# A change to a kernel

A Trainium2 kernel in Tile. Each change is traced through the code before it is run; then its result is given, and at the end why.

## The inputs

From the reference program:

~~~python
kernel_name = 'mk_decoder_preln_d1_seqx_r8_2b5367'
~~~

The reference program's inputs, by name, type and shape:

~~~text
x: float32 [16, 64, 512]
ctx_4096: float32 [16, 64, 512]
mask_1x1xSxS2_ff0: float32 [1, 1, 64, 64]
L0_xattn_Wq: float32 [4096, 512]
L0_xattn_Wk: float32 [1024, 512]
L0_xattn_Wv: float32 [1024, 512]
L0_xattn_Wo: float32 [512, 4096]
L0_xattn_q_norm_w: float32 [128]
L0_xattn_k_norm_w: float32 [128]
L0_ffn_gate_w: float32 [16, 512]
L0_ffn_bias: float32 [16]
L0_ffn_Wg: float32 [16, 256, 512]
L0_ffn_Wu: float32 [16, 256, 512]
L0_ffn_Wd: float32 [16, 512, 256]
L0_ffn_Sg: float32 [256, 512]
L0_ffn_Su: float32 [256, 512]
L0_ffn_Sd: float32 [512, 256]
~~~

## The kernel

This version passes the check below.

~~~python
from contextlib import ExitStack
import concourse.bass as bass
import concourse.tile as tile
from concourse import mybir
from concourse._compat import with_exitstack
from concourse.masks import make_identity, make_upper_triangular
F32 = mybir.dt.float32
I32 = mybir.dt.int32
AF = mybir.ActivationFunctionType
ALU = mybir.AluOpType
AX = mybir.AxisListType
P = 128
N, C, L = 16, 64, 512
NT = N * C // P
DC = L // P
KVH, GRP, HD = 8, 4, 128
E, FI = 16, 256
TOPK = 4
LH = L // 2
LE = 8
GE = 4
EPS = 1e-5
RB = NT
NB = 47
SURE = 32
WB = 4
ROUND = float(3 << 22)
@with_exitstack
def decoder_layer(
    ctx: ExitStack,
    tc: tile.TileContext,
    x: bass.AP,
    ctxt: bass.AP,
    mask: bass.AP,
    wq: bass.AP,
    wk: bass.AP,
    wv: bass.AP,
    wo: bass.AP,
    qw: bass.AP,
    kw: bass.AP,
    gate: bass.AP,
    bias: bass.AP,
    wg: bass.AP,
    wu: bass.AP,
    wd: bass.AP,
    sg: bass.AP,
    su: bass.AP,
    sd: bass.AP,
    halves: bass.AP,
    blocks: bass.AP,
    before: bass.AP,
    out: bass.AP,
):
    nc = tc.nc
    V, S, T, G = nc.vector, nc.scalar, nc.tensor, nc.gpsimd
    const = ctx.enter_context(tc.tile_pool(name="const", bufs=1))
    keep = ctx.enter_context(tc.tile_pool(name="keep", bufs=1))
    small = ctx.enter_context(tc.tile_pool(name="small", bufs=4))
    wqp = ctx.enter_context(tc.tile_pool(name="wqp", bufs=2))
    heads = ExitStack()
    kvp = heads.enter_context(tc.tile_pool(name="kvp", bufs=1))
    psum = ctx.enter_context(tc.tile_pool(name="psum", bufs=3, space=bass.MemoryType.PSUM))
    def bank(tag, bufs):
        return psum.tile([P, 512], F32, tag=tag, name=tag, bufs=bufs)
    def mm_bank():
        return bank("mm", 2)
    def tr_bank():
        return bank("tr", 2)
    def sc_bank():
        return bank("sc", 4)
    xnT = keep.tile([P, DC, NT * P], F32, tag="xnT", name="xnT")
    acc = keep.tile([P, NT, L], F32, tag="acc", name="acc")
    kT = kvp.tile([P, KVH, NT * P], F32, tag="kT", name="kT")
    v = kvp.tile([P, NT, KVH * HD], F32, tag="v", name="v")
    dram = ctx.enter_context(tc.tile_pool(name="dram", bufs=1, space=bass.MemoryType.DRAM))
    rows_d = dram.tile([NT * P + P, L], F32, tag="rows", name="rows_d")
    p1 = ExitStack()
    one = p1.enter_context(tc.tile_pool(name="one", bufs=1))
    two = p1.enter_context(tc.tile_pool(name="two", bufs=2))
    xs = one.tile([P, N, LH], F32, tag="xs", name="xs")
    xf = one.tile([P, N * LH], F32, tag="xn", name="xf")
    xn = xf.rearrange("p (n l) -> p n l", n=N)
    xg = xf.rearrange("p (g n e) -> p g n e", n=N, e=LE)
    wk_sb = one.tile([P, DC, KVH * HD], F32, tag="wk", name="wk_sb")
    wv_sb = one.tile([P, DC, KVH * HD], F32, tag="wv", name="wv_sb")
    ctx_tiles = {}
    def load_ctx(i):
        ct = two.tile([P, DC, P], F32, tag="ctx", name="ct")
        nc.sync.dma_start(ct, ctxt[i])
        ctx_tiles[i] = ct
    load_ctx(0)
    for h in range(2):
        cols = slice(h * 512, (h + 1) * 512)
        nc.sync.dma_start(wk_sb[:, :, cols], wk[:, :, cols])
    for q in range(4):
        for h in range(2):
            S.dma_start(
                xs[h * C : (h + 1) * C, 4 * q : 4 * q + 4, :],
                x[4 * q : 4 * q + 4, :, h * LH : (h + 1) * LH].rearrange("n c l -> c n l"),
            )
    load_ctx(1)
    for h in range(2):
        cols = slice(h * 512, (h + 1) * 512)
        nc.sync.dma_start(wv_sb[:, :, cols], wv[:, :, cols])
    ident = const.tile([P, P], F32, tag="ident", name="ident")
    make_identity(nc, ident)
    halves_sb = const.tile([P, P], F32, tag="halves", name="halves_sb")
    G.dma_start(halves_sb, halves)
    blocks_sb = const.tile([P, P], F32, tag="blocks", name="blocks_sb")
    G.dma_start(blocks_sb, blocks)
    before_sb = const.tile([P, E, E], F32, tag="before", name="before_sb")
    G.dma_start(before_sb, before.partition_broadcast(P))
    mask_sb = const.tile([P, C], F32, tag="mask", name="mask_sb")
    for h in range(2):
        G.dma_start(mask_sb[h * C : (h + 1) * C, :], mask)
    qw_sb = const.tile([P, 1], F32, tag="qw", name="qw_sb")
    G.dma_start(qw_sb, qw)
    kw_sb = const.tile([P, 1], F32, tag="kw", name="kw_sb")
    G.dma_start(kw_sb, kw)
    kqw_sb = const.tile([P, 1], F32, tag="kqw", name="kqw_sb")
    V.tensor_mul(kqw_sb, kw_sb, qw_sb)
    gate_sb = const.tile([P, DC, E], F32, tag="gate", name="gate_sb")
    G.dma_start(gate_sb, gate)
    bias_sb = const.tile([P, E], F32, tag="bias", name="bias_sb")
    G.dma_start(bias_sb, bias.partition_broadcast(P))
    eps_sb = const.tile([P, 1], F32, tag="eps", name="eps_sb")
    V.memset(eps_sb, EPS)
    heps_sb = const.tile([P, 1], F32, tag="heps", name="heps_sb")
    V.memset(heps_sb, HD * EPS)
    wq_tiles = {}
    def load_wq(g):
        w = wqp.tile([P, DC, GRP * HD], F32, tag="wq", name="wq_sb")
        nc.sync.dma_start(w, wq[g])
        wq_tiles[g] = w
    def split_norm(dst_of, src):
        st = small.tile([P, N, 6], F32, tag="st", name="st", bufs=1)
        mv = small.tile([P, N, 2], F32, tag="mv", name="mv", bufs=1)
        for n in range(N):
            V.bn_stats(st[:, n, :], src[:, n, :])
            V.bn_aggr(mv[:, n, :], st[:, n, :])
        mh = small.tile([P, N], F32, tag="mh", name="mh", bufs=1)
        V.tensor_copy(mh, mv[:, :, 0])
        pm = tr_bank()
        T.matmul(pm[:, :N], halves_sb, mh, start=True, stop=True)
        mean = small.tile([P, N], F32, tag="mean", name="mean", bufs=1)
        V.tensor_copy(mean, pm[:, :N])
        dev = small.tile([P, N], F32, tag="dev", name="dev", bufs=1)
        V.tensor_sub(dev, mh, mean)
        V.tensor_mul(dev, dev, dev)
        V.tensor_add(dev, dev, mv[:, :, 1])
        pv = tr_bank()
        T.matmul(pv[:, :N], halves_sb, dev, start=True, stop=True)
        std = small.tile([P, N], F32, tag="std", name="std", bufs=1)
        S.activation(std, pv[:, :N], AF.Sqrt, bias=eps_sb)
        rstd = small.tile([P, N], F32, tag="rstd", name="rstd", bufs=1)
        V.reciprocal(rstd, std)
        for n in range(N):
            dst = dst_of(n)
            row = src[:, n, :]
            if len(dst.shape) == 3:
                row = row.rearrange("p (g e) -> p g e", e=LE)
            V.tensor_scalar(
                dst, row, mean[:, n : n + 1], rstd[:, n : n + 1], ALU.subtract, ALU.mult
            )
    def keys_values(i):
        ct = ctx_tiles.pop(i)
        if i + 2 < NT:
            load_ctx(i + 2)
        kraw = two.tile([P, KVH, HD], F32, tag="kraw", name="kraw")
        ss = small.tile([P, KVH], F32, tag="ss", name="ss")
        for h in range(2):
            kp = mm_bank()
            for d in range(DC):
                T.matmul(
                    kp, ct[:, d, :], wk_sb[:, d, h * 512 : (h + 1) * 512],
                    start=(d == 0), stop=(d == DC - 1),
                )
            kh = kraw[:, 4 * h : 4 * h + 4, :]
            S.activation(kh.rearrange("p h d -> p (h d)"), kp, AF.Square)
            V.tensor_reduce(ss[:, 4 * h : 4 * h + 4], kh, AX.X, ALU.add)
            V.tensor_copy(kh.rearrange("p h d -> p (h d)"), kp)
        for h in range(2):
            vp = mm_bank()
            for d in range(DC):
                T.matmul(
                    vp, ct[:, d, :], wv_sb[:, d, h * 512 : (h + 1) * 512],
                    start=(d == 0), stop=(d == DC - 1),
                )
            S.copy(v[:, i, h * 512 : (h + 1) * 512], vp)
        rk = small.tile([P, KVH], F32, tag="rk", name="rk")
        S.activation(rk, ss, AF.Sqrt, bias=eps_sb, scale=1.0 / HD)
        V.reciprocal(rk, rk)
        V.tensor_mul(kraw, kraw, rk.unsqueeze(2).to_broadcast([P, KVH, HD]))
        for h in range(2):
            tp = tr_bank()
            for j in range(4):
                T.transpose(tp[:, j * P : (j + 1) * P], kraw[:, 4 * h + j, :], ident)
            S.activation(
                kT[:, 4 * h : 4 * h + 4, i * P : (i + 1) * P],
                tp.rearrange("p (j t) -> p j t", j=4), AF.Copy, scale=kqw_sb,
            )
    def batch_attention(q):
        g0 = q * GE * LE
        def group(g, rows=slice(0, P)):
            return xf[rows, (q * GE + g) * P : (q * GE + g + 1) * P]
        qp = tr_bank()
        for g in range(GE):
            T.transpose(qp[:, g * P : (g + 1) * P], group(g), ident)
        qt = two.tile([P, GE, P], F32, tag="qt1", name="qt1")
        S.copy(qt.rearrange("p g c -> p (g c)"), qp)
        probs = []
        for h in range(2):
            hs = slice(h * C, (h + 1) * C)
            sp = sc_bank()
            for g in range(GE):
                T.matmul(
                    sp[:, g * P : (g + 1) * P], group(g, hs), group(g, hs),
                    start=True, stop=True,
                )
            pr = two.tile([P, GE, P], F32, tag="pr", name="pr", bufs=3)
            V.scalar_tensor_tensor(
                pr, sp.rearrange("p (g m) -> p g m", g=GE), C**-0.5,
                blocks_sb.unsqueeze(1).to_broadcast([P, GE, P]), ALU.mult, ALU.add,
            )
            nm = small.tile([P, GE], F32, tag="nm", name="nm")
            V.tensor_reduce(nm, pr, AX.X, ALU.max, negate=True)
            rs = small.tile([P, GE], F32, tag="rs", name="rs")
            for g in range(GE):
                S.activation(
                    pr[:, g, :], pr[:, g, :], AF.Exp, bias=nm[:, g : g + 1],
                    accum_out=rs[:, g : g + 1],
                )
            V.reciprocal(rs, rs)
            V.tensor_mul(pr, pr, rs.unsqueeze(2).to_broadcast([P, GE, P]))
            probs.append(pr)
        mp = sc_bank()
        for h in range(2):
            tp = tr_bank()
            for g in range(GE):
                T.transpose(tp[:, g * P : (g + 1) * P], probs[h][:, g, :], ident)
            pt = two.tile([P, GE, P], F32, tag="pt1", name="pt1")
            S.copy(pt.rearrange("p g n -> p (g n)"), tp)
            for g in range(GE):
                T.matmul(
                    mp[h * C : (h + 1) * C, g * P : (g + 1) * P],
                    qt[:, g, h * C : (h + 1) * C], pt[:, g, :], start=True, stop=True,
                )
        xv = xs[:, :, g0 : g0 + GE * LE].rearrange("p n (g e) -> p g n e", e=LE)
        V.tensor_add(xv, mp.rearrange("p (g n e) -> p g n e", g=GE, e=LE), xv)
    keys_values(0)
    split_norm(lambda n: xg[:, :, n, :], xs)
    for n in range(N):
        xv = xs[:, n, :].rearrange("p (g e) -> p g e", e=LE)
        G.tensor_add(xv, xv, xg[:, :, n, :])
    keys_values(1)
    for i in range(4):
        batch_attention(2 * i)
        keys_values(i + 2)
        batch_attention(2 * i + 1)
    for h2 in range(2):
        for h in range(2):
            G.dma_start(
                acc[h2 * C : (h2 + 1) * C, :, h * LH : (h + 1) * LH],
                xs[h * C : (h + 1) * C, :, :].rearrange("c (i b) l -> c i b l", b=2)[:, :, h2, :],
            )
    split_norm(lambda n: xn[:, n, :], xs)
    load_wq(0)
    load_wq(1)
    keys_values(6)
    keys_values(7)
    for n0 in range(0, N, 4):
        for k in range(2):
            tp = tr_bank()
            for j in range(4):
                T.transpose(tp[:, j * P : (j + 1) * P], xn[:, n0 + j, k * P : (k + 1) * P], ident)
            for h in range(2):
                src = tp.rearrange("p (j h c) -> p j h c", j=4, h=2)[:, :, h, :]
                dst = xnT[:, 2 * h + k, n0 * C : (n0 + 4) * C].rearrange("p (j c) -> p j c", j=4)
                if h == 0:
                    V.tensor_copy(dst, src)
                else:
                    S.copy(dst, src)
    p1.close()
    work = heads.enter_context(tc.tile_pool(name="work", bufs=2))
    shared = ctx.enter_context(tc.tile_pool(name="shared", bufs=1, side="right"))
    route = ctx.enter_context(tc.tile_pool(name="route", bufs=1, side="right"))
    wo_tiles = {}
    def load_wo(g):
        w = work.tile([P, GRP, L], F32, tag="wo", name="wo_sb")
        nc.sync.dma_start(w, wo[g])
        wo_tiles[g] = w
    qk_tiles = {}
    def queries(g, u):
        th = u // 2
        if u % 2 == 0:
            qk = work.tile([P, 8, 5 * C], F32, tag="qk", name="qk", bufs=3)
            G.tensor_copy(
                qk[:, :, 2 * C : 3 * C],
                kT[:, g, th * 512 : (th + 1) * 512].rearrange("p (b k) -> p b k", k=C),
            )
            qk_tiles[g, th] = qk
        qk, w = qk_tiles[g, th], wq_tiles[g]
        for h in (2 * (u % 2), 2 * (u % 2) + 1):
            qp = mm_bank()
            for d in range(DC):
                T.matmul(
                    qp, w[:, d, h * HD : (h + 1) * HD], xnT[:, d, th * 512 : (th + 1) * 512],
                    start=(d == 0), stop=(d == DC - 1),
                )
            c0 = (h + h // 2) * C
            S.copy(qk[:, :, c0 : c0 + C], qp.rearrange("p (b q) -> p b q", q=C))
    def softmaxed(g, u):
        qk = qk_tiles[g, u // 2]
        pr = work.tile([P, 8, C], F32, tag="prob", name="prob")
        by_pair = pr.rearrange("p (j h b) k -> p j b h k", j=2, h=2)
        for j in range(2):
            ss = small.tile([P, 2, 2], F32, tag="qss", name="qss")
            sps = []
            for b in range(2):
                at = qk[:, 4 * (u % 2) + 2 * j + b, :]
                sp = sc_bank()
                T.matmul(sp[:, : 3 * C], at[:, : 2 * C], at[:, : 3 * C], start=True, stop=True)
                T.matmul(sp[:, 3 * C : 6 * C], at[:, 3 * C :], at[:, 2 * C :], start=True, stop=True)
                for hp in range(2):
                    own = sp[:, hp * 4 * C : hp * 4 * C + 2 * C]
                    V.scalar_tensor_tensor(
                        own, own, 1.0, ident, ALU.mult, ALU.mult, accum_out=ss[:, b, hp : hp + 1]
                    )
                sps.append(sp)
            S.activation(ss, ss, AF.Ln, bias=heps_sb)
            S.activation(ss, ss, AF.Exp, scale=-0.5)
            for b in range(2):
                V.tensor_tensor(
                    by_pair[:, j, b], sps[b][:, 2 * C : 4 * C].rearrange("p (h k) -> p h k", h=2),
                    ss[:, b, :].unsqueeze(2).to_broadcast([P, 2, C]), ALU.mult,
                )
        V.tensor_add(pr, pr, mask_sb.unsqueeze(1).to_broadcast([P, 8, C]))
        mx = small.tile([P, 8], F32, tag="mx", name="mx")
        V.tensor_reduce(mx, pr, AX.X, ALU.max)
        V.tensor_sub(pr, pr, mx.unsqueeze(2).to_broadcast([P, 8, C]))
        S.activation(pr, pr, AF.Exp)
        sm = small.tile([P, 8], F32, tag="sm", name="sm")
        V.tensor_reduce(sm, pr, AX.X, ALU.add)
        V.reciprocal(sm, sm)
        V.tensor_mul(pr, pr, sm.unsqueeze(2).to_broadcast([P, 8, C]))
        return pr
    def attended(g, u, pr):
        tp = tr_bank()
        for a in range(4):
            T.transpose(
                tp[:, a * P : (a + 1) * P], pr[:, 2 * a : 2 * a + 2, :], ident
            )
        pt = work.tile([P, 2, 2 * P], F32, tag="pt", name="pt")
        S.copy(pt.rearrange("p j t -> p (j t)"), tp)
        at = work.tile([P, 2 * GRP, P], F32, tag="at", name="at")
        pv = [sc_bank() for _ in range(2)]
        for j in range(2):
            for b in range(2):
                rows = slice(b * C, (b + 1) * C)
                T.matmul(
                    pv[b][:, j * 256 : (j + 1) * 256],
                    v[rows, 2 * u + j, g * HD : (g + 1) * HD], pt[rows, j, :],
                    start=True, stop=True,
                )
        V.tensor_copy(at[:, :, :C], pv[0].rearrange("p (a q) -> p a q", a=2 * GRP))
        S.copy(at[:, :, C:], pv[1].rearrange("p (a q) -> p a q", a=2 * GRP))
        return at
    def projected(g, u, at):
        w = wo_tiles[g]
        for j in range(2):
            i = 2 * u + j
            op = mm_bank()
            for h in range(GRP):
                T.matmul(
                    op, at[:, j * GRP + h, :], w[:, h, :], start=(h == 0), stop=(h == GRP - 1)
                )
            V.tensor_add(acc[:, i, :], op, acc[:, i, :])
    def normed_tile(i):
        st = small.tile([P, 6], F32, tag="st3", name="st3")
        mv = small.tile([P, 2], F32, tag="mv3", name="mv3")
        V.bn_stats(st, acc[:, i, :])
        V.bn_aggr(mv, st)
        rs = small.tile([P, 1], F32, tag="rs3", name="rs3")
        S.activation(rs, mv[:, 1:2], AF.Sqrt, bias=eps_sb)
        V.reciprocal(rs, rs)
        xm = route.tile([P, L], F32, tag="xm", name="xm", bufs=2)
        V.tensor_scalar(xm, acc[:, i, :], mv[:, 0:1], rs, ALU.subtract, ALU.mult)
        tp = tr_bank()
        for d in range(DC):
            T.transpose(tp[:, d * P : (d + 1) * P], xm[:, d * P : (d + 1) * P], ident)
        S.copy(xnT[:, :, i * P : (i + 1) * P], tp.rearrange("p (d t) -> p d t", d=DC))
        nc.sync.dma_start(rows_d[i * P : (i + 1) * P, :], xm)
    zero_sb = route.tile([P, L], F32, tag="xm", name="zero_sb", bufs=2)
    G.memset(zero_sb, 0.0)
    G.dma_start(rows_d[NT * P :, :], zero_sb)
    ones_sb = route.tile([P, P], F32, tag="ones", name="ones_sb")
    G.memset(ones_sb, 1.0)
    tri_sb = route.tile([P, P], F32, tag="tri", name="tri_sb")
    make_upper_triangular(nc, tri_sb, diag=False)
    iota_sb = route.tile([P, P], F32, tag="iota", name="iota_sb")
    G.iota(iota_sb, [[1, P]], channel_multiplier=0, allow_small_or_imprecise_dtypes=True)
    region_sb = route.tile([P, E], F32, tag="region", name="region_sb")
    G.iota(region_sb, [[NT * P, E]], channel_multiplier=0, allow_small_or_imprecise_dtypes=True)
    choice_sb = route.tile([P, TOPK, E], F32, tag="choice", name="choice_sb")
    G.iota(choice_sb, [[1, TOPK], [0, E]], channel_multiplier=0, allow_small_or_imprecise_dtypes=True)
    token_sb = route.tile([P, NT], F32, tag="token", name="token_sb")
    G.iota(token_sb, [[P, NT]], base=-NT * P, channel_multiplier=1, allow_small_or_imprecise_dtypes=True)
    part_i = route.tile([P, 1], I32, tag="parti", name="part_i")
    G.iota(part_i, [[0, 1]], channel_multiplier=1)
    owner_i = route.tile([P, 1], I32, tag="owneri", name="owner_i")
    V.tensor_single_scalar(owner_i, part_i, 3, ALU.logical_shift_right)
    first_i = route.tile([P, 1], I32, tag="firsti", name="first_i")
    V.tensor_single_scalar(first_i, part_i, RB - 1, ALU.bitwise_and)
    owner_sb = route.tile([P, 1], F32, tag="owner", name="owner_sb")
    V.tensor_copy(owner_sb, owner_i)
    first_sb = route.tile([P, 1], F32, tag="first", name="first_sb")
    V.tensor_copy(first_sb, first_i)
    V.tensor_scalar_mul(first_sb, first_sb, float(P))
    pad_sb = route.tile([P, 1], F32, tag="pad", name="pad_sb")
    V.tensor_copy(pad_sb, part_i)
    V.tensor_scalar_add(pad_sb, pad_sb, float(NT * P))
    taken = route.tile([P, NT + 1, E], F32, tag="taken", name="taken")
    V.memset(taken[:, 0, :], 0.0)
    def routed(i):
        lp = tr_bank()
        for d in range(DC):
            T.matmul(
                lp[:, :E], xnT[:, d, i * P : (i + 1) * P], gate_sb[:, d, :],
                start=(d == 0), stop=(d == DC - 1),
            )
        sc = route.tile([P, E], F32, tag="rsc", name="rsc", bufs=2)
        S.activation(sc, lp[:, :E], AF.Sigmoid)
        V.tensor_add(sc, sc, bias_sb)
        other = sc.unsqueeze(1).to_broadcast([P, E, E])
        own = sc.unsqueeze(2).to_broadcast([P, E, E])
        gt = route.tile([P, E, E], F32, tag="gt", name="gt", bufs=1)
        eq = route.tile([P, E, E], F32, tag="eq", name="eq", bufs=1)
        rank = route.tile([P, E], F32, tag="rank", name="rank", bufs=2)
        V.tensor_tensor(gt, other, own, ALU.is_gt)
        V.tensor_tensor(eq, other, own, ALU.is_equal)
        V.tensor_mul(eq, eq, before_sb)
        V.tensor_add(gt, gt, eq)
        V.tensor_reduce(rank, gt, AX.X, ALU.add)
        sel = route.tile([P, E], F32, tag="sel", name="sel", bufs=2)
        V.tensor_single_scalar(sel, rank, TOPK - 0.5, ALU.is_lt)
        cw = route.tile([P, E], F32, tag="cw", name="cw", bufs=2)
        den = route.tile([P, 1], F32, tag="den", name="den", bufs=2)
        V.tensor_mul(cw, sel, sc)
        V.tensor_reduce(den, cw, AX.X, ALU.add)
        V.tensor_scalar_add(den, den, 1e-20)
        V.reciprocal(den, den)
        V.tensor_scalar_mul(cw, cw, den)
        V.tensor_add(taken[:, i + 1, :], taken[:, i, :], sel)
        pp = tr_bank()
        T.matmul(pp[:, :E], ones_sb, taken[:, i, :], start=True, stop=False)
        T.matmul(pp[:, :E], tri_sb, sel, start=False, stop=True)
        slot = route.tile([P, E], F32, tag="slot", name="slot", bufs=2)
        V.tensor_add(slot, pp[:, :E], region_sb)
        oh = route.tile([P, TOPK, E], F32, tag="oh", name="oh", bufs=2)
        V.tensor_tensor(oh, rank.unsqueeze(1).to_broadcast([P, TOPK, E]), choice_sb, ALU.is_equal)
        pick = route.tile([P, 2, TOPK, E], F32, tag="pick", name="pick", bufs=2)
        V.tensor_mul(pick[:, 0], oh, slot.unsqueeze(1).to_broadcast([P, TOPK, E]))
        V.tensor_mul(pick[:, 1], oh, cw.unsqueeze(1).to_broadcast([P, TOPK, E]))
        got = route.tile([P, 2, TOPK], F32, tag="got", name="got", bufs=2)
        V.tensor_reduce(got, pick, AX.X, ALU.add)
        col = route.tile([P, TOPK], F32, tag="col", name="col", bufs=2)
        V.tensor_scalar(col, got[:, 0], 1.0 / P, (P - 1) / (2.0 * P), ALU.mult, ALU.subtract)
        V.tensor_scalar(col, col, ROUND, ROUND, ALU.add, ALU.subtract)
        row = route.tile([P, TOPK], F32, tag="row", name="row", bufs=2)
        V.scalar_tensor_tensor(row, col, -float(P), got[:, 0], ALU.mult, ALU.add)
        val = route.tile([P, TOPK], F32, tag="val", name="val", bufs=2)
        V.tensor_scalar(val, row, -1.0, token_sb[:, i : i + 1], ALU.mult, ALU.add)
        for k in range(TOPK):
            at_col = route.tile([P, P], F32, tag="atcol", name="at_col", bufs=4)
            V.tensor_scalar(at_col, iota_sb, col[:, k : k + 1], None, ALU.is_equal)
            at_row = route.tile([P, 2, P], F32, tag="atrow", name="at_row", bufs=4)
            V.tensor_scalar(
                at_row[:, 0], iota_sb, row[:, k : k + 1], val[:, k : k + 1], ALU.is_equal, ALU.mult
            )
            V.tensor_scalar(
                at_row[:, 1], iota_sb, row[:, k : k + 1], got[:, 1, k : k + 1], ALU.is_equal, ALU.mult
            )
            first, last = i == 0 and k == 0, i == NT - 1 and k == TOPK - 1
            T.matmul(
                table[:, : 2 * P], at_col, at_row.rearrange("p s t -> p (s t)"), start=first, stop=last
            )
    shared_w = {}
    def load_shared():
        sw1 = wqp.tile([P, 2, DC, FI], F32, tag="wq", name="sw1")
        sw2 = wqp.tile([P, FI // P, L], F32, tag="wq", name="sw2")
        nc.sync.dma_start(sw1[:, 0], sg)
        nc.sync.dma_start(sw1[:, 1], su)
        nc.sync.dma_start(sw2, sd)
        shared_w[1], shared_w[2] = sw1, sw2
    def shared_hidden(th):
        z = shared.tile([P, FI // P, 512], F32, tag="sz", name="sz", bufs=1)
        sw1 = shared_w[1]
        for ic in range(FI // P):
            ps = [sc_bank() for _ in range(2)]
            for s in range(2):
                for d in range(DC):
                    T.matmul(
                        ps[s], sw1[:, s, d, ic * P : (ic + 1) * P],
                        xnT[:, d, th * 512 : (th + 1) * 512],
                        start=(d == 0), stop=(d == DC - 1),
                    )
            si = shared.tile([P, 512], F32, tag="ssi", name="ssi", bufs=2)
            S.activation(si, ps[0], AF.Silu)
            V.tensor_mul(z[:, ic, :], ps[1], si)
        return z
    def shared_out(th, z, j, queue):
        sw2 = shared_w[2]
        op = mm_bank()
        for ic in range(FI // P):
            T.matmul(
                op, z[:, ic, j * P : (j + 1) * P], sw2[:, ic, :],
                start=(ic == 0), stop=(ic == FI // P - 1),
            )
        i = th * 4 + j
        V.tensor_add(acc[:, i, :], op, acc[:, i, :])
        queue.dma_start(out[i * P : (i + 1) * P, :], acc[:, i, :])
    def shared_half(th, queue):
        z = shared_hidden(th)
        for j in range(4):
            shared_out(th, z, j, queue)
    load_wo(0)
    for u in range(NT // 2):
        queries(0, u)
    late = None
    for g in range(KVH):
        if g + 2 < KVH:
            load_wq(g + 2)
        if g + 1 < KVH:
            load_wo(g + 1)
        else:
            load_shared()
            table = sc_bank()
        for u in range(NT // 2):
            pr = softmaxed(g, u)
            if late is not None:
                projected(*late)
                if late[0] == KVH - 1:
                    for i in (2 * late[1], 2 * late[1] + 1):
                        normed_tile(i)
                        routed(i)
            if g + 1 < KVH:
                queries(g + 1, u)
            late = (g, u, attended(g, u, pr))
    projected(*late)
    for i in (NT - 2, NT - 1):
        normed_tile(i)
    for i in (NT - 2, NT - 1):
        routed(i)
    totals = route.tile([P, E, RB], F32, tag="totals", name="totals")
    V.tensor_copy(totals, taken[:, NT, :].unsqueeze(2).to_broadcast([P, E, RB]))
    np_ = tr_bank()
    T.matmul(np_[:, 0:1], totals.rearrange("p e r -> p (e r)"), ones_sb[:, 0:1], start=True, stop=True)
    used = route.tile([P, 1], F32, tag="used", name="used")
    V.tensor_tensor(used, np_[:, 0:1], first_sb, ALU.is_gt)
    jp = tr_bank()
    T.matmul(jp[:, 0:1], tri_sb, used, start=True, stop=True)
    place = route.tile([P, 1], F32, tag="place", name="place")
    V.tensor_copy(place, jp[:, 0:1])
    chosen = route.tile([P, NB + 1], F32, tag="chosen", name="chosen")
    V.tensor_scalar(chosen, iota_sb[:, : NB + 1], place, used, ALU.is_equal, ALU.mult)
    table_sb = route.tile([P, 2 * P], F32, tag="table", name="table_sb")
    V.tensor_copy(table_sb, table[:, : 2 * P])
    bp = tr_bank()
    T.matmul(bp[:1, 128 : 128 + NB + 1], owner_sb, chosen, start=True, stop=True)
    T.matmul(bp[:1, 192 : 192 + NB + 1], ones_sb[:, 0:1], chosen, start=True, stop=True)
    T.matmul(bp[:, : NB + 1], table_sb[:, :P], chosen, start=True, stop=True)
    T.matmul(bp[:, 64 : 64 + NB + 1], table_sb[:, P:], chosen, start=True, stop=True)
    expert = route.tile([1, NB + 1], F32, tag="expert", name="expert")
    V.tensor_copy(expert, bp[:1, 128 : 128 + NB + 1])
    fresh = route.tile([1, NB + 1], F32, tag="fresh", name="fresh")
    V.memset(fresh, 1.0)
    runs, turns = (t[:, :SURE].rearrange("o (w r) -> o w r", w=WB) for t in (expert, fresh))
    V.tensor_tensor(turns[:, :, 1:], runs[:, :, 1:], runs[:, :, : SURE // WB - 1], ALU.not_equal)
    V.tensor_tensor(
        fresh[:, SURE : SURE + 1], expert[:, SURE : SURE + 1], expert[:, SURE - 1 : SURE], ALU.not_equal
    )
    V.tensor_tensor(
        fresh[:, SURE + 2 :], expert[:, SURE + 2 :], expert[:, SURE : NB - 1], ALU.not_equal
    )
    V.tensor_mul(fresh, fresh, bp[:1, 192 : 192 + NB + 1])
    in_use = route.tile([1, 1], F32, tag="inuse", name="in_use")
    V.tensor_reduce(in_use, bp[:1, 192 : 192 + NB + 1], AX.X, ALU.add)
    steer = route.tile([1, 2, NB + 1], I32, tag="steer", name="steer")
    count = route.tile([1, 1], I32, tag="count", name="count")
    V.tensor_copy(count, in_use)
    V.tensor_copy(steer[:, 0, :], expert)
    V.tensor_copy(steer[:, 1, :], fresh)
    idx = route.tile([P, NB + 1], I32, tag="idx", name="idx")
    V.tensor_scalar_add(idx, bp[:, : NB + 1], pad_sb)
    weight = route.tile([P, NB + 1], F32, tag="weight", name="weight")
    V.tensor_copy(weight, bp[:, 64 : 64 + NB + 1])
    shared_half(0, nc.sync)
    heads.close()
    moe = ctx.enter_context(tc.tile_pool(name="moe", bufs=2))
    w1_tiles = [moe.tile([P, 2, DC, FI], F32, tag=f"w1{b}", name="w1", bufs=1) for b in range(WB)]
    w2_tiles = [moe.tile([P, FI // P, L], F32, tag=f"w2{b}", name="w2", bufs=1) for b in range(WB)]
    def block(j):
        return SURE // WB * (j % WB) + j // WB if j < SURE else j
    def buffer(j):
        return j % WB if j < SURE else (WB - 1, 0)[j % 2]
    def load_expert(j):
        b = block(j)
        e = nc.sync.value_load(steer[0:1, 0, b : b + 1], min_val=0, max_val=E - 1)
        new = nc.sync.value_load(steer[0:1, 1, b : b + 1], min_val=0, max_val=1)
        for dst, src in (
            (w1_tiles[buffer(j)][:, 0], wg), (w1_tiles[buffer(j)][:, 1], wu), (w2_tiles[buffer(j)], wd),
        ):
            nc.sync.dma_start(
                dst, src[bass.ds(e, 1)].rearrange("o p c f -> p (o c) f"), cond=(new != 0)
            )
    xg_further = [moe.tile([P, L], F32, tag=f"xgf{k}", name="xg", bufs=1) for k in range(4)]
    def gathered(j):
        b = block(j)
        xg = moe.tile([P, L], F32, tag="xg", name="xg", bufs=6) if j < SURE else xg_further[j % 4]
        G.indirect_dma_start(
            xg, None, rows_d, bass.IndirectOffsetOnAxis(idx[:, b : b + 1], axis=0)
        )
        return xg
    def rows_turned(xg):
        tp = tr_bank()
        for d in range(DC):
            T.transpose(tp[:, d * P : (d + 1) * P], xg[:, d * P : (d + 1) * P], ident)
        xt = moe.tile([P, DC, P], F32, tag="xt", name="xt", bufs=3)
        S.copy(xt.rearrange("p d t -> p (d t)"), tp)
        return xt
    def hidden(j, xt):
        hp = sc_bank()
        for d in range(DC):
            T.matmul(
                hp, xt[:, d, :], w1_tiles[buffer(j)][:, :, d, :], start=(d == 0), stop=(d == DC - 1)
            )
        z = moe.tile([P, FI], F32, tag="z", name="z", bufs=3)
        S.activation(z, hp[:, :FI], AF.Silu)
        V.tensor_mul(z, hp[:, FI:], z)
        return z
    def hidden_turned(z):
        tp = tr_bank()
        for c in range(FI // P):
            T.transpose(tp[:, c * P : (c + 1) * P], z[:, c * P : (c + 1) * P], ident)
        zt = moe.tile([P, FI // P, P], F32, tag="zt", name="zt", bufs=3)
        V.tensor_copy(zt.rearrange("p c t -> p (c t)"), tp[:, :FI])
        return zt
    def combined(j, zt):
        b = block(j)
        op = mm_bank()
        for c in range(FI // P):
            T.matmul(
                op, zt[:, c, :], w2_tiles[buffer(j)][:, c, :], start=(c == 0), stop=(c == FI // P - 1)
            )
        y = moe.tile([P, L], F32, tag="y", name="y", bufs=6)
        S.activation(y, op, AF.Copy, scale=weight[:, b : b + 1])
        G.indirect_dma_start(
            out, bass.IndirectOffsetOnAxis(idx[:, b : b + 1], axis=0), y, None,
            bounds_check=NT * P - 1, oob_is_err=False, compute_op=ALU.add,
        )
    AHEAD = 4
    for j in range(WB - 1):
        load_expert(j)
    xgs = {j: gathered(j) for j in range(AHEAD)}
    shared_half(1, G)
    xts = {0: rows_turned(xgs.pop(0))}
    zs = {}
    for j in range(SURE + 1):
        if j + AHEAD < SURE + 2:
            xgs[j + AHEAD] = gathered(j + AHEAD)
        if j + 1 < SURE:
            xts[j + 1] = rows_turned(xgs.pop(j + 1))
        zt = hidden_turned(zs.pop(j - 1)) if j > 0 else None
        if j < SURE:
            zs[j] = hidden(j, xts.pop(j))
        if zt is not None:
            combined(j - 1, zt)
        if j + WB - 1 <= SURE + 1 and j + WB - 1 != SURE:
            load_expert(j + WB - 1)
    load_expert(SURE)
    blocks_used = nc.values_load(
        count[0:1, 0:1],
        engines=[
            mybir.EngineType.PE, mybir.EngineType.DVE, mybir.EngineType.Activation,
            mybir.EngineType.Pool, mybir.EngineType.SP,
        ],
        min_val=SURE, max_val=NB,
    )
    def further(j0):
        pair = [j for j in (j0, j0 + 1) if j < NB]
        after = [j for j in (j0 + 2, j0 + 3) if j < NB]
        with tc.If(blocks_used > j0):
            xts = [rows_turned(xgs.pop(j)) for j in pair]
            for j in after:
                xgs[j] = gathered(j)
            zs = [hidden(j, xt) for j, xt in zip(pair, xts)]
            for j, z in zip(pair, zs):
                combined(j, hidden_turned(z))
            if after:
                for j in after:
                    load_expert(j)
                further(j0 + 2)
    further(SURE)
def kernel(**inputs):
    import numpy as np
    import concourse.bacc as bacc
    from concourse.bass_utils import run_bass_kernel_spmd
    def given(name):
        return np.asarray(inputs[name])
    def chunked(w, parts=None):
        w = w.reshape(parts or 1, -1, w.shape[-1] // P, P).transpose(0, 3, 2, 1)
        return w if parts else w[0]
    wo = given("L0_xattn_Wo").reshape(L, KVH, GRP, HD).transpose(1, 3, 2, 0)
    at = np.arange(P)
    laid = {
        "x": given("x"),
        "ctxt": chunked(given("ctx_4096").reshape(N * C, L), NT),
        "mask": given("mask_1x1xSxS2_ff0").reshape(C, C),
        "wq": chunked(given("L0_xattn_Wq"), KVH),
        "wk": chunked(given("L0_xattn_Wk")),
        "wv": chunked(given("L0_xattn_Wv")),
        "wo": wo,
        "qw": given("L0_xattn_q_norm_w").reshape(HD, 1),
        "kw": given("L0_xattn_k_norm_w").reshape(HD, 1),
        "gate": chunked(given("L0_ffn_gate_w")),
        "bias": given("L0_ffn_bias"),
        "wg": chunked(given("L0_ffn_Wg"), E),
        "wu": chunked(given("L0_ffn_Wu"), E),
        "wd": chunked(given("L0_ffn_Wd"), E),
        "sg": chunked(given("L0_ffn_Sg")),
        "su": chunked(given("L0_ffn_Su")),
        "sd": chunked(given("L0_ffn_Sd")),
        "halves": np.where(at[:, None] % C == at[None, :] % C, 0.5, 0.0).astype(np.float32),
        "blocks": np.where(at[:, None] % LE == at[None, :] % LE, 0.0, -1e30).astype(np.float32),
        "before": (np.arange(E)[None, :] < np.arange(E)[:, None]).astype(np.float32),
    }
    nc = bacc.Bacc("TRN2", target_bir_lowering=False, num_devices=1)
    arrays, args = {}, []
    for name, a in laid.items():
        a = np.ascontiguousarray(a)
        arrays[f"in_{name}_dram"] = a
        args.append(
            nc.dram_tensor(f"in_{name}_dram", a.shape, mybir.dt.from_np(a.dtype), kind="ExternalInput").ap()
        )
    args.append(nc.dram_tensor("out_0_dram", (N * C, L), F32, kind="ExternalOutput").ap())
    with tile.TileContext(nc) as tc:
        decoder_layer(tc, *args)
    r = run_bass_kernel_spmd(nc, [arrays], core_ids=[0])
    return r.results[0]["out_0_dram"].reshape(N, C, L)
~~~

## The check

Each version is built for the chip and then run in the instruction-level simulator with its race detector on. The run must end, and the outputs must be finite and agree with the reference within bounds. A version can fail by a data race, a semaphore race, a deadlock, NaN or inf, wrong values, a read of memory that it has not written, or a refusal by the build. The simulator fills memory that was never written with NaN and refuses most reads of bytes that still belong to an earlier tile. Tile gives a tile its slot at its first write; tiles of one tag take their slots in the order in which the code first writes them, while other ready work may be reordered; a deadlock over slots is found when the kernel is built.

## Change 1, to the kernel above

~~~diff
--- before.py
+++ after.py
@@ -125,8 +125,6 @@
     G.dma_start(bias_sb, bias.partition_broadcast(P))
     eps_sb = const.tile([P, 1], F32, tag="eps", name="eps_sb")
     V.memset(eps_sb, EPS)
-    heps_sb = const.tile([P, 1], F32, tag="heps", name="heps_sb")
-    V.memset(heps_sb, HD * EPS)
     wq_tiles = {}
     def load_wq(g):
         w = wqp.tile([P, DC, GRP * HD], F32, tag="wq", name="wq_sb")
@@ -289,6 +287,17 @@
         w = work.tile([P, GRP, L], F32, tag="wo", name="wo_sb")
         nc.sync.dma_start(w, wo[g])
         wo_tiles[g] = w
+    def inverse_root(x, add, n):
+        x1 = small.tile([P, n], F32, tag=f"ir{n}", name="ir_x")
+        V.tensor_scalar_add(x1, x, add)
+        y = small.tile([P, n], F32, tag=f"iy{n}", name="ir_y")
+        V.tensor_scalar(y.bitcast(I32), x1.bitcast(I32), -0.5, float(0x5F3759DF), ALU.mult, ALU.add)
+        t = small.tile([P, n], F32, tag=f"it{n}", name="ir_t")
+        for _ in range(3):
+            V.tensor_mul(t, y, y)
+            V.scalar_tensor_tensor(t, t, -0.5, x1, ALU.mult, ALU.mult)
+            V.scalar_tensor_tensor(y, t, 1.5, y, ALU.add, ALU.mult)
+        return y
     qk_tiles = {}
     def queries(g, u):
         th = u // 2
@@ -327,12 +336,11 @@
                         own, own, 1.0, ident, ALU.mult, ALU.mult, accum_out=ss[:, b, hp : hp + 1]
                     )
                 sps.append(sp)
-            S.activation(ss, ss, AF.Ln, bias=heps_sb)
-            S.activation(ss, ss, AF.Exp, scale=-0.5)
+            rs = inverse_root(ss.rearrange("p b h -> p (b h)"), HD * EPS, 4)
             for b in range(2):
                 V.tensor_tensor(
                     by_pair[:, j, b], sps[b][:, 2 * C : 4 * C].rearrange("p (h k) -> p h k", h=2),
-                    ss[:, b, :].unsqueeze(2).to_broadcast([P, 2, C]), ALU.mult,
+                    rs[:, 2 * b : 2 * b + 2].unsqueeze(2).to_broadcast([P, 2, C]), ALU.mult,
                 )
         V.tensor_add(pr, pr, mask_sb.unsqueeze(1).to_broadcast([P, 8, C]))
         mx = small.tile([P, 8], F32, tag="mx", name="mx")
~~~

### Trace

1. The hunks in order.
   - Hunk 1 removes the const tile `heps_sb` and its memset.
   - Hunk 2 adds `inverse_root`, with three tiles from `small` (4 bufs each) under tags `ir4`, `iy4` and `it4`. Each is [P, 4] F32, and VectorE does all the work.
   - Hunk 3 replaces the two ScalarE activations on `ss` with a call giving `rs` [P, 4]. The multiply's second input becomes a broadcast of `rs[:, 2*b : 2*b+2]`.

2. Removed name. Does anything else read `heps_sb`? Its one reader was `S.activation(ss, ss, AF.Ln, bias=heps_sb)`, which goes too. `keys_values`, `split_norm` and `normed_tile` use `eps_sb`, which stays.

3. Formula. The old pair gave exp(-0.5·ln(ss + HD·EPS)), which is (ss + 0.00128)^-0.5. The new call passes `HD * EPS` as an fp32 immediate to `V.tensor_scalar_add(x1, x, add)`, so x1 is the same argument.

4. The integer guess. `V.tensor_scalar(y.bitcast(I32), x1.bitcast(I32), -0.5, float(0x5F3759DF), ALU.mult, ALU.add)` has no shift. Does fp32 arithmetic ruin it? The Trainium skill says VectorE converts integer operands to fp32, exact only below 2^24.
   - For x1 = 128, the bits are 0x43000000 = 1124073472. Times -0.5 is -562036736. Adding 1597463007 gives about 1035426271.
   - Near 1.04e9 the fp32 spacing is 64, so the guess is off by up to roughly 100 integer units, counting the rounding of the input and of the constant.
   - With 2^23 units per binade, that is about 1e-5 relative, far below the guess's own 3.4 percent. The result lies inside the int32 range, and its bits are a positive float near 0.09.
   - mult and add are arithmetic ops, so this is not the raw-bit mode of the shifts. With int32 on both sides, conversion in and out is the wanted behaviour.

5. Newton trips. Trip one: t = y², then t = (t·-0.5)·x1, then y = (t + 1.5)·y, which is the correct step y(1.5 - 0.5·x·y²). The error runs 3.4e-2, about 1.7e-3, about 5e-6, then fp32 rounding on the third trip. The outputs `t` and `y` coincide exactly with one input, element for element. Two-source instructions have no 2-port mode, so no half-split overlap arises. Accuracy is no worse than the table Ln and Exp.

6. Extreme x1. Can NaN appear? `ss` is the sum over the diagonal of q·q, since `ident` zeroes the rest, so it is non-negative and x1 ≥ about 0.00128. Then y ≤ about 28, y² is finite, and a guess within 3.4 percent converges. The bits of x1 have sign 0, so no negative integer enters. Nothing non-finite arises.

7. Who writes `ss` before the read? The four `accum_out=ss[:, b, hp : hp + 1]` writes for b, hp in {0,1} cover all four columns. `ss.rearrange("p b h -> p (b h)")` orders them as index 2b + hp. The reader takes `rs[:, 2 * b : 2 * b + 2]`: columns 0,1 for b=0 and 2,3 for b=1, matching `ss[:, b, :]`. `unsqueeze(2).to_broadcast([P, 2, C])` has the old shape.

8. Order on VectorE. The removed ScalarE steps carried a VectorE→ScalarE→VectorE wait pair. The new chain is VectorE after VectorE, where the Trainium skill warns that the DRAIN does not make a same-engine read-after-write safe. Is each pair ordered? Tile records read-after-write dependencies per tile access and emits the waits. `y` is written through `y.bitcast(I32)`, a view of the same tile, and read as F32 on the same bytes. No raw address or critical section bypasses the tracking.

9. Slots. First trip: j=0 takes slot 0 of each tag. j=1 takes slot 1, and the next unit takes slots 2 and 3. The fifth call reuses slot 0, whose last reader is an earlier `V.tensor_tensor` for `by_pair`, or the last Newton op for `ir4` and `it4`. Over 8·4·2 = 64 calls no tile is held past its own j, so no slot cycle arises. `ss` itself is now read once and freed earlier.

10. PSUM. `sps` still holds two of four `sc` banks until the multiplies. While `table` holds one (g = 7), three remain, as before. The chain in between touches only SBUF, so no new bank access occurs. Each `V.tensor_tensor` still has a single PSUM input.

11. Operand rules. All new operands are 4-byte SBUF, starting at partition 0, so both inputs begin in one quadrant. Scalars are immediates. The two F32/I32 views have equal element size.

12. Space, in bytes per partition with 32-byte padding.
   - const 3296 before, 3264 now. keep 32768. wqp 16384. kvp 65536.
   - small: 832 for single-buffer tags plus ten tags of 128 = 2112, now 2112 + 3·4·32 = 2496. The common sum is 120448.
   - First phase: `one` is 4·16384 = 65536; `two` is 4096 + 8192 + 4096 + 6144 + 4096 = 26624. Total 212608.
   - Attention phase: work is 16384 + 30720 + 4096 + 4096 + 8192 = 63488; shared 8192; route 20448. Total 212576.
   - 224 KiB less 16 KiB is about 208 KiB, about 212,800 bytes. The margin is about 200 bytes, where it was about 550. An unseen builder reserve above about 200 bytes would refuse it; no printed line shows one.

13. Weighing. Values, order, slots and operands close. The riskiest new access is the int32 view written into `y` and re-read as F32; it closes on the tracked tile and the three Newton steps. The remaining doubt is the space margin of about 200 bytes, which still fits on the printed figures. The forecast is that the version passes.

Verdict before the run: it passes the check (chance of passing: 83 in 100).

### Result

The version passed the check.

## Why change 1 passed

A near version deadlocked:

~~~text
DeadlockException: Deadlock detected!
Tile sc_4208 (needed by I-4209, InstMatmult from kernel.py::331) is waiting for a slot of tag 'sc' (without tag= or offset=, a tile's tag is its name) of pool 'psum' (bufs=4); all of that tag's slots are held by sc_3866, sc_4193, sc_4198, sc_4203.
If the tiles on a line above must be live at the same time, raise bufs= for their tag or give some of them another tag.
  line 754, in kernel: with tile.TileContext(nc) as tc:
~~~

From that version to this one:

~~~diff
--- before.py
+++ after.py
@@ -323,10 +323,10 @@
         pr = work.tile([P, 8, C], F32, tag="prob", name="prob")
         by_pair = pr.rearrange("p (j h b) k -> p j b h k", j=2, h=2)
-        ss = small.tile([P, 2, 2, 2], F32, tag="qss", name="qss")
-        sps = {}
         for j in range(2):
+            ss = small.tile([P, 2, 2], F32, tag="qss", name="qss")
+            sps = []
             for b in range(2):
                 at = qk[:, 4 * (u % 2) + 2 * j + b, :]
-                sp = sps[j, b] = sc_bank()
+                sp = sc_bank()
                 T.matmul(sp[:, : 3 * C], at[:, : 2 * C], at[:, : 3 * C], start=True, stop=True)
                 T.matmul(sp[:, 3 * C : 6 * C], at[:, 3 * C :], at[:, 2 * C :], start=True, stop=True)
@@ -334,13 +334,13 @@
                     own = sp[:, hp * 4 * C : hp * 4 * C + 2 * C]
                     V.scalar_tensor_tensor(
-                        own, own, 1.0, ident, ALU.mult, ALU.mult, accum_out=ss[:, j, b, hp : hp + 1]
+                        own, own, 1.0, ident, ALU.mult, ALU.mult, accum_out=ss[:, b, hp : hp + 1]
                     )
-        rs = inverse_root(ss.rearrange("p j b h -> p (j b h)"), HD * EPS, 8)
-        rs = rs.rearrange("p (j b h) -> p j b h", j=2, b=2)
-        for (j, b), sp in sps.items():
-            V.tensor_tensor(
-                by_pair[:, j, b], sp[:, 2 * C : 4 * C].rearrange("p (h k) -> p h k", h=2),
-                rs[:, j, b, :].unsqueeze(2).to_broadcast([P, 2, C]), ALU.mult,
-            )
+                sps.append(sp)
+            rs = inverse_root(ss.rearrange("p b h -> p (b h)"), HD * EPS, 4)
+            for b in range(2):
+                V.tensor_tensor(
+                    by_pair[:, j, b], sps[b][:, 2 * C : 4 * C].rearrange("p (h k) -> p h k", h=2),
+                    rs[:, 2 * b : 2 * b + 2].unsqueeze(2).to_broadcast([P, 2, C]), ALU.mult,
+                )
         V.tensor_add(pr, pr, mask_sb.unsqueeze(1).to_broadcast([P, 8, C]))
         mx = small.tile([P, 8], F32, tag="mx", name="mx")
~~~

The new inverse root is safe where it sits: inside `for j in range(2):`, after `sps = []` and two `sc_bank()` calls. Each pass needs two `sc` banks, and the multiplies that read `sps[b]` release them before the next `j` needs more. `table = sc_bank()` takes one of the four from its first write in `routed(0)`, leaving three.

The near version kept `sps = {}` across both `j` passes and called `inverse_root(..., 8)` after all four score tiles, so four banks had to be live together. With `table` holding one, the fourth score matmul waits for a slot, while the multiplies that would release the others wait, through `rs`, on that fourth tile's sums. The message shows this: `sc_4208` waits, and `sc_3866`, `sc_4193`, `sc_4198`, `sc_4203` hold all of `bufs=4`. The three evenly spaced names are likely the other score tiles and `sc_3866` likely `table`; the message does not name them so. The rule, at most `bufs` live tiles per tag, comes from the message. The original kernel already had the per-`j` `sps = []`. The near version gave no program, so nothing of it reached a chip.

Values hold because three Newton steps refine the integer guess.

The trace in hindsight. Step 10 decided it: two score banks per pass, three free beside `table`. Its "(g = 7)" is loose: by the code's order `table` is first written in `routed(0)`, after `softmaxed(7, 1)`, so three remain from `attended(7, 1)` on.

Step 5 is false in "The outputs `t` and `y` coincide exactly with one input": in `V.tensor_mul(t, y, y)` the output `t` is neither input. Step 9 errs in "the last Newton op for `ir4` and `it4`": `x1` of tag `ir4` is last read by `V.scalar_tensor_tensor(t, t, -0.5, x1, ALU.mult, ALU.mult)` of the third trip, one op before the last. The verdict is untouched by either.

The numbers recount: 1035426271 for the guess at 128, 212608 and 212576 bytes, about 200 bytes of margin, 64 calls. The pass settles step 12's doubt about an unseen builder reserve and, for the simulator only, step 4's int32 conversion; the chip was not run.

To carry over. When work that frees PSUM tiles is batched or moved across a loop, count the tiles of that tag live before the first release, add any long-lived holder such as an accumulating table, and compare the sum with `bufs`.
